# Zero-valued semaphore waits in the attention and shared-expert phases: starting counts on five semaphores and a peeled first trip

A Trainium2 kernel in raw Bass, reviewed for correctness before it was run.

## The reference

~~~python
import numpy as np
import jax
import jax.numpy as jnp
def _softmax(x, axis=-1):
    return jax.nn.softmax(x, axis=axis)
def _gelu(x):
    return jax.nn.gelu(x, approximate=True)
def _silu(x):
    return jax.nn.silu(x)
def _sigmoid(x):
    return jax.nn.sigmoid(x)
def _layernorm(x, axis=-1, eps=1e-05):
    m = jnp.mean(x, axis=axis, keepdims=True)
    v = jnp.var(x, axis=axis, keepdims=True)
    return (x - m) / jnp.sqrt(v + eps)
def _scatter_add(tgt, idx, src, axis=0):
    return tgt.at[idx].add(src)
def _segment_sum(src, seg, n):
    return jax.ops.segment_sum(src, seg, n)
kernel_name = 'mk_decoder_postln_d1_seqx_r4_3c2bed'
def setup_inputs(seed: int=0):
    np.random.seed(seed)
    _w = jnp.asarray
    def _rec_inputs():
        import jax
        import jax.numpy as jnp
        _rk = jax.random.key(seed)
        x = -0.0002928 + 1 * jax.random.normal(jax.random.fold_in(_rk, 1), (1, 2048, 256), jnp.float32)
        _lenS = 2048 - jax.random.randint(jax.random.fold_in(_rk, 7), (1,), 0, max(1, 2048 // 4) + 1, jnp.int32)
        _lenS2 = 1601 - jax.random.randint(jax.random.fold_in(_rk, 8), (1,), 0, max(1, 1601 // 4) + 1, jnp.int32)
        _ctx_1024P = jax.random.normal(jax.random.fold_in(_rk, 11), (1, 16, 256), jnp.float32)
        _ctx_1024c = jax.random.dirichlet(jax.random.fold_in(_rk, 511), 0.3 * jnp.ones((16,), jnp.float32), (1, 1601))
        _ctx_1024t = jnp.einsum('bsk,bkd->bsd', _ctx_1024c, _ctx_1024P)
        _ctx_1024t = _ctx_1024t * jax.lax.rsqrt(jnp.mean(jnp.square(_ctx_1024t)) + 1e-12) * 0.953939
        ctx_1024 = -1.39393e-06 + 0.999914 * (_ctx_1024t + 0.3 * jax.random.normal(jax.random.fold_in(_rk, 611), (1, 1601, 256), jnp.float32))
        return (x, ctx_1024)
    x, ctx_1024 = _rec_inputs()
    def _L0_attn_setup():
        import jax, jax.numpy as jnp
        import numpy as np
        B_SZ, SEQ, D_IN = (8, 1024, 256)
        STATE, HEADS = (256, 16)
        HEAD_DIM = STATE // HEADS
        LN_EPS = 1e-05
        key = jax.random.key(seed)
        ks = jax.random.split(key, 10)
        inp = {'x': jax.random.normal(ks[0], (B_SZ, SEQ, D_IN), dtype=jnp.float32), 'W_in': jax.random.normal(ks[1], (STATE, D_IN), dtype=jnp.float32) * (1.0 / np.sqrt(D_IN)), 'b_in': jnp.zeros((STATE,), dtype=jnp.float32), 'log_A': jax.random.normal(ks[2], (HEADS, HEAD_DIM), dtype=jnp.float32) * 0.1 + 0.1, 'B_p': jax.random.normal(ks[3], (HEADS, HEAD_DIM), dtype=jnp.float32) * 0.1 + 0.1, 'C_p': jax.random.normal(ks[4], (HEADS, HEAD_DIM), dtype=jnp.float32) * 0.1 + 0.1, 'W_out': jax.random.normal(ks[5], (STATE, STATE), dtype=jnp.float32) * (1.0 / np.sqrt(STATE)), 'b_out': jnp.zeros((STATE,), dtype=jnp.float32), 'gamma': jnp.ones((STATE,), dtype=jnp.float32), 'beta': jnp.zeros((STATE,), dtype=jnp.float32)}
        return inp
    _L0_attn_all = _L0_attn_setup()
    _L0_attn_in = {k: v for k, v in _L0_attn_all.items() if k in ('W_in', 'b_in', 'log_A', 'B_p', 'C_p', 'W_out', 'b_out', 'gamma', 'beta')}
    del _L0_attn_all
    def _L0_xattn_setup():
        import jax, jax.numpy as jnp
        import numpy as np
        HEADS = 8
        DIM_HEAD = 64
        DIM = 256
        CTX_DIM = 256
        HIDDEN = HEADS * DIM_HEAD
        key = jax.random.key(seed)
        ks = jax.random.split(key, 7)
        b, n, m = (2, 512, 512)
        x = jax.random.normal(ks[0], (b, n, DIM), dtype=jnp.float32)
        context = jax.random.normal(ks[1], (b, m, CTX_DIM), dtype=jnp.float32)
        Wq = jax.random.normal(ks[2], (DIM, HIDDEN), dtype=jnp.float32) * (1.0 / np.sqrt(DIM))
        Wk = jax.random.normal(ks[3], (CTX_DIM, HIDDEN), dtype=jnp.float32) * (1.0 / np.sqrt(CTX_DIM))
        Wv = jax.random.normal(ks[4], (CTX_DIM, HIDDEN), dtype=jnp.float32) * (1.0 / np.sqrt(CTX_DIM))
        Wo = jax.random.normal(ks[5], (HIDDEN, DIM), dtype=jnp.float32) * (1.0 / np.sqrt(HIDDEN))
        bo = jax.random.normal(ks[6], (DIM,), dtype=jnp.float32) * 0.01
        return {'x': x, 'context': context, 'Wq': Wq, 'Wk': Wk, 'Wv': Wv, 'Wo': Wo, 'bo': bo}
    _L0_xattn_all = _L0_xattn_setup()
    _L0_xattn_in = {k: v for k, v in _L0_xattn_all.items() if k in ('Wq', 'Wk', 'Wv', 'Wo', 'bo')}
    del _L0_xattn_all
    def _L0_ffn_setup():
        import jax, jax.numpy as jnp
        import numpy as np
        B, S, H = (2, 512, 256)
        N, F, SF, K = (16, 256, 1024, 1)
        key = jax.random.key(seed)
        ks = jax.random.split(key, 7)
        std = 0.02
        return {'hidden_states': jax.random.normal(ks[0], (B, S, H), dtype=jnp.float32), 'router_w': jax.random.normal(ks[1], (N, H), dtype=jnp.float32) * std, 'gate_up_proj': jax.random.normal(ks[2], (N, H, 2 * F), dtype=jnp.float32) * std, 'down_proj': jax.random.normal(ks[3], (N, F, H), dtype=jnp.float32) * std, 'shared_gate_w': jax.random.normal(ks[4], (SF, H), dtype=jnp.float32) * std, 'shared_up_w': jax.random.normal(ks[5], (SF, H), dtype=jnp.float32) * std, 'shared_down_w': jax.random.normal(ks[6], (H, SF), dtype=jnp.float32) * std}
    _L0_ffn_all = _L0_ffn_setup()
    _L0_ffn_in = {k: v for k, v in _L0_ffn_all.items() if k in ('router_w', 'gate_up_proj', 'down_proj', 'shared_gate_w', 'shared_up_w', 'shared_down_w')}
    del _L0_ffn_all
    return {'x': x, 'ctx_1024': ctx_1024, 'L0_attn_W_in': _L0_attn_in['W_in'], 'L0_attn_b_in': _L0_attn_in['b_in'], 'L0_attn_log_A': _L0_attn_in['log_A'], 'L0_attn_B_p': _L0_attn_in['B_p'], 'L0_attn_C_p': _L0_attn_in['C_p'], 'L0_attn_W_out': _L0_attn_in['W_out'], 'L0_attn_b_out': _L0_attn_in['b_out'], 'L0_attn_gamma': _L0_attn_in['gamma'], 'L0_attn_beta': _L0_attn_in['beta'], 'L0_xattn_Wq': _L0_xattn_in['Wq'], 'L0_xattn_Wk': _L0_xattn_in['Wk'], 'L0_xattn_Wv': _L0_xattn_in['Wv'], 'L0_xattn_Wo': _L0_xattn_in['Wo'], 'L0_xattn_bo': _L0_xattn_in['bo'], 'L0_ffn_router_w': _L0_ffn_in['router_w'], 'L0_ffn_gate_up_proj': _L0_ffn_in['gate_up_proj'], 'L0_ffn_down_proj': _L0_ffn_in['down_proj'], 'L0_ffn_shared_gate_w': _L0_ffn_in['shared_gate_w'], 'L0_ffn_shared_up_w': _L0_ffn_in['shared_up_w'], 'L0_ffn_shared_down_w': _L0_ffn_in['shared_down_w']}
def reference(x, ctx_1024, L0_attn_W_in, L0_attn_b_in, L0_attn_log_A, L0_attn_B_p, L0_attn_C_p, L0_attn_W_out, L0_attn_b_out, L0_attn_gamma, L0_attn_beta, L0_xattn_Wq, L0_xattn_Wk, L0_xattn_Wv, L0_xattn_Wo, L0_xattn_bo, L0_ffn_router_w, L0_ffn_gate_up_proj, L0_ffn_down_proj, L0_ffn_shared_gate_w, L0_ffn_shared_up_w, L0_ffn_shared_down_w):
    import jax
    import jax.numpy as jnp
    def _L0_attn_ref(x, W_in, b_in, log_A, B_p, C_p, W_out, b_out, gamma, beta):
        import jax, jax.numpy as jnp
        import numpy as np
        B_SZ, SEQ, D_IN = (8, 1024, 256)
        STATE, HEADS = (256, 16)
        HEAD_DIM = STATE // HEADS
        LN_EPS = 1e-05
        Bsz, S, _ = x.shape
        H, Dh = log_A.shape
        h = jnp.einsum('bsd,ed->bse', x, W_in) + b_in
        h = h.reshape(Bsz, S, H, Dh)
        decay = jnp.exp(-jax.nn.softplus(log_A))
        def step(s, xt):
            s = s * decay + B_p * xt
            return (s, C_p * s)
        s0 = jnp.zeros((Bsz, H, Dh), dtype=h.dtype)
        _, ys = jax.lax.scan(step, s0, jnp.swapaxes(h, 0, 1))
        y = jnp.swapaxes(ys, 0, 1).reshape(Bsz, S, H * Dh)
        out = jnp.einsum('bse,fe->bsf', y, W_out) + b_out
        mu = out.mean(-1, keepdims=True)
        var = out.var(-1, keepdims=True)
        return (out - mu) * jax.lax.rsqrt(var + LN_EPS) * gamma + beta
    def _L0_xattn_ref(x, context, Wq, Wk, Wv, Wo, bo):
        import jax, jax.numpy as jnp
        import numpy as np
        HEADS = 8
        DIM_HEAD = 64
        DIM = 256
        CTX_DIM = 256
        HIDDEN = HEADS * DIM_HEAD
        b, n, _ = x.shape
        m = context.shape[1]
        scale = DIM_HEAD ** (-0.5)
        q = (x @ Wq).reshape(b, n, HEADS, DIM_HEAD).transpose(0, 2, 1, 3)
        k = (context @ Wk).reshape(b, m, HEADS, DIM_HEAD).transpose(0, 2, 1, 3)
        v = (context @ Wv).reshape(b, m, HEADS, DIM_HEAD).transpose(0, 2, 1, 3)
        scores = jnp.einsum('bhnd,bhmd->bhnm', q, k) * scale
        attn = jax.nn.softmax(scores, axis=-1)
        out = jnp.einsum('bhnm,bhmd->bhnd', attn, v)
        out = out.transpose(0, 2, 1, 3).reshape(b, n, HIDDEN)
        return out @ Wo + bo
    def _L0_ffn_ref(hidden_states, router_w, gate_up_proj, down_proj, shared_gate_w, shared_up_w, shared_down_w):
        import jax, jax.numpy as jnp
        import numpy as np
        B, S, H = (2, 512, 256)
        N, F, SF, K = (16, 256, 1024, 1)
        b, s, h = hidden_states.shape
        hidden = hidden_states.reshape(-1, h)
        t = hidden.shape[0]
        logits = hidden @ router_w.T
        top_vals, top_idx = jax.lax.top_k(logits, K)
        scores = jnp.full_like(logits, -jnp.inf)
        scores = scores.at[jnp.arange(t)[:, None], top_idx].set(top_vals)
        scores = jax.nn.sigmoid(scores.astype(jnp.float32)).astype(hidden.dtype)
        routed_in = hidden[None, :, :] * scores.T[:, :, None]
        gate_up = jnp.einsum('nth,nhf->ntf', routed_in, gate_up_proj)
        gate, up = jnp.split(gate_up, 2, axis=-1)
        routed_out = jnp.einsum('ntf,nfh->nth', up * jax.nn.silu(gate), down_proj)
        expert_sum = routed_out.sum(axis=0)
        shared = jax.nn.silu(hidden @ shared_gate_w.T) * (hidden @ shared_up_w.T) @ shared_down_w.T
        return (shared + expert_sum).reshape(b, s, h)
    x = _layernorm(x + _L0_attn_ref(x, L0_attn_W_in, L0_attn_b_in, L0_attn_log_A, L0_attn_B_p, L0_attn_C_p, L0_attn_W_out, L0_attn_b_out, L0_attn_gamma, L0_attn_beta), axis=-1)
    x = _layernorm(x + _L0_xattn_ref(x, ctx_1024, L0_xattn_Wq, L0_xattn_Wk, L0_xattn_Wv, L0_xattn_Wo, L0_xattn_bo), axis=-1)
    x = _layernorm(x + _L0_ffn_ref(x, L0_ffn_router_w, L0_ffn_gate_up_proj, L0_ffn_down_proj, L0_ffn_shared_gate_w, L0_ffn_shared_up_w, L0_ffn_shared_down_w), axis=-1)
    return x
_drawn_inputs = setup_inputs
def setup_inputs(seed=0):
    import zlib
    import numpy as np
    out = dict(_drawn_inputs(seed))
    spreads = {'L0_attn_b_in': (0.0, 0.372),
     'L0_attn_b_out': (0.0, 0.1),
     'L0_attn_gamma': (1.0, 0.2),
     'L0_attn_beta': (0.0, 0.1)}
    factors = {'L0_attn_log_A': 8.0,
     'L0_xattn_bo': 6.315,
     'L0_ffn_router_w': 8.0,
     'L0_ffn_gate_up_proj': 8.0,
     'L0_ffn_down_proj': 8.0,
     'L0_ffn_shared_gate_w': 8.0,
     'L0_ffn_shared_up_w': 8.0,
     'L0_ffn_shared_down_w': 8.0}
    for name, (base, spread) in spreads.items():
        noise = np.random.default_rng([zlib.crc32(name.encode()), seed]).standard_normal(out[name].shape)
        drawn = base * np.exp(spread * noise) if base else spread * noise
        out[name] = jnp.asarray(drawn.astype(out[name].dtype))
    for name, factor in factors.items():
        out[name] = (out[name] * factor).astype(out[name].dtype)
    return out
~~~

## The kernel before

This version passed the check below.

Parts that the change does not touch are left out, as marked.

~~~python
from contextlib import ExitStack
import concourse.bass as bass
from concourse import mybir
F32 = mybir.dt.float32
F32R = mybir.dt.float32r
I32 = mybir.dt.int32
ALU = mybir.AluOpType
ACT = mybir.ActivationFunctionType
AX = mybir.AxisListType
P = 128
S, D = 2048, 256
TILES = S // P
DK = D // P
KEYS = 1601
KEYS_PAD = 1602
KT = (KEYS + P - 1) // P
LAST = KEYS - (KT - 1) * P
HEADS, DH = 8, 64
HID = HEADS * DH
PAIRS = HEADS // 2
QC = 512
CHUNKS = S // QC
QT = QC // P
EPS = 1e-5
KC = [(0, 402), (402, 400), (802, 400), (1202, 400)]
def before_attention(nc, io, mem):
    K1, K2, V, ident = mem["K1"], mem["K2"], mem["V"], mem["ident"]
    with ExitStack() as ctx:
        def sb(name, shape, dt=F32):
            return ctx.enter_context(nc.sbuf_tensor(name, shape, dt))
        def sem(name):
            return ctx.enter_context(nc.semaphore(name))
# ... lines 33 to 51 left out
        banks = [ctx.enter_context(nc.psum_tensor(f"bank_a{i}", [P, 512], F32)) for i in range(8)]
# ... lines 53 to 70 left out
        G = TILES // 4
# ... lines 72 to 77 left out
        def order(key, val, tr, out=None):
            n = 0
            for t in range(TILES):
                if out:
                    out(t)
                for kind, u in kv[n:n + 2]:
                    (key if kind == "k" else val)(u)
                n += 2
                if tr and t == TILES - 2:
# ... lines 87 to 160 left out
        def _(act):
# ... lines 162 to 176 left out
            def value(n):
                rows_n = P if n < KT - 1 else LAST
                act.wait_ge(p_v, n + 1)
                act.activation(V[0:rows_n, n, :], banks[6 + n % 2][0:rows_n, :], ACT.Copy).then_inc(a_v, 1)
# ... lines 181 to 193 left out
        def _(dve):
# ... lines 195 to 208 left out
            for n in range(8):
# ... lines 210 to 214 left out
                dve.tensor_tensor_scan(u, decay[:, 2, e:e + 1].to_broadcast([P, 512]), u,
                                       state[:, e, c * 512 - 1:c * 512] if c else 0.0,
                                       ALU.mult, ALU.add).then_inc(v_scan, 1)
            def key_low(n):
# ... lines 219 to 258 left out
        def _(pe):
# ... lines 260 to 292 left out
            def val(n):
                rows_n = P if n < KT - 1 else LAST
                if n >= 2:
                    pe.wait_ge(a_v, n - 1)
                for k in range(DK):
                    mm = pe.matmul(banks[6 + n % 2][0:rows_n, :], ctxT[:, k, n * P:n * P + rows_n], wv[:, k, :],
                                   start=(k == 0), stop=(k == DK - 1))
                mm.then_inc(p_v, 1)
            def transpose(t):
                pe.wait_ge(v_x1, t + 1)
                if t >= 2:
                    pe.wait_ge(a_t, t - 1)
                for k in range(DK):
                    mm = pe.transpose(banks[t % 2][:, k * P:(k + 1) * P], z[:, t, k * P:(k + 1) * P], ident[:])
                mm.then_inc(p_t, 1)
            order(key, val, transpose, out_proj)
STEP_MX = 1 + 2 * QT * len(KC)
CHUNK_MX = PAIRS * STEP_MX + 2
G_ADDS = KT - 3
RING = 4
def attention(nc, io, mem):
    K1, K2, V, ident = mem["K1"], mem["K2"], mem["V"], mem["ident"]
    with ExitStack() as ctx:
        def sb(name, shape, dt=F32):
            return ctx.enter_context(nc.sbuf_tensor(name, shape, dt))
        def sem(name):
            return ctx.enter_context(nc.semaphore(name))
        wq = sb("wq", [P, DK, HID])
        wo = sb("wo", [P, PAIRS, D])
        x1T = sb("x1T", [P, DK, QC])
        x1 = sb("x1", [P, QT, D])
        Q1 = sb("Q1", [P, 2, 2, QC], F32R)
        Q2 = sb("Q2", [P, 2, 2, QC], F32R)
        probs = sb("probs", [P, RING, 2 * QC])
# ... lines 327 to 341 left out
        st = [ctx.enter_context(nc.psum_tensor(f"st{i}", [P, 2 * QC], F32)) for i in range(2)]
        av = ctx.enter_context(nc.psum_tensor("av", [P, QC], F32))
        misc = ctx.enter_context(nc.psum_tensor("misc", [P, QC], F32))
        mx = [ctx.enter_context(nc.psum_tensor(f"mx{i}", [P, QC], F32)) for i in range(2)]
# ... lines 346 to 349 left out
        p_mx, v_mx, v_nm, p_mT, v_mT = sem("p_mx"), sem("v_mx"), sem("v_nm"), sem("p_mT"), sem("v_mT")
        p_qk = sem("p_qk")
        a_probs = sem("a_probs")
        p_pv = sem("p_pv")
        v_add, g_add = sem("v_add"), sem("g_add")
        a_av, p_sum, v_misc, v_o = sem("a_av"), sem("p_sum"), sem("v_misc"), sem("v_o")
        p_wo, v_r, v_mv3, g_rs3, v_x2 = sem("p_wo"), sem("v_r"), sem("v_mv3"), sem("g_rs3"), sem("v_x2")
        v_stats = sem("v_stats")
        s_free = sem("s_free")
        v_link3, g_link3, g_ones = sem("v_link3"), sem("g_link3"), sem("g_ones")
        def rows_of(t):
            return P if t < KT - 1 else LAST
        def mx_use(c, p, j):
            return c * CHUNK_MX + STEP_MX * (p + 1) + j
        def out_use(c, last):
            return c * CHUNK_MX + STEP_MX * (PAIRS if last else PAIRS + 1)
        def sum_use(c, p, last):
            return c * 2 * PAIRS + (2 * p + 2 - (1 if last and p == PAIRS - 1 else 0))
        def parity(p):
            return (p + 1) % 2
        block = ctx.enter_context(nc.Block())
        @block.sync
        def _(sp):
            sp.dma_start(wq[:], io["wq"].rearrange("(k p) n -> p k n", p=P)).then_inc(d_w, 16)
            sp.dma_start(x1T[:], io["x1T"].rearrange("(k p) n -> p k n", p=P)[:, :, 0:QC]).then_inc(d_x1Tc, 16)
            sp.dma_start(wo[:], io["wo"].rearrange("(k p) n -> p k n", p=P)).then_inc(d_w, 16)
            sp.dma_start(x1[:], io["x1b"].rearrange("(t p) n -> p t n", p=P)[:, 0:QT, :]).then_inc(d_x1c, 16)
            def queries(F, par, n):
                sp.wait_ge(a_hi, (F + 1) * 2)
                sp.sem_inc(s_free, 1)
                if n:
                    sp.wait_ge(p_qk, (F - 1) * KT)
                sp.sem_inc(s_free, 1)
                sp.dma_start(Q2[0:DH, par].bitcast(F32), Q1[0:DH, par].bitcast(F32)).then_inc(d_q2[par], 16)
            def maxima(F, par):
                sp.wait_ge(v_mT, F + 1)
                for h in range(2):
                    sp.dma_start(Q2[DH:DH + 1, par, h, :].bitcast(F32), mrow[QT * h:QT * h + QT, par, :].bitcast(F32)
                                 ).then_inc(d_m[par], 16)
            def chunk(c, last):
                for p in range(PAIRS):
                    F = c * PAIRS + (p + 1)
                    if not (last and p == PAIRS - 1):
                        queries(F, parity(p), True)
                    if p == PAIRS - 2 and not last:
                        sp.wait_ge(p_q, (c + 1) * PAIRS)
                        sp.sem_inc(s_free, 1)
                        sp.sem_inc(s_free, 1)
                        sp.dma_start(x1T[:], io["x1T"].rearrange("(k p) n -> p k n", p=P)[:, :, bass.ds((c + 1) * QC, QC)]
                                     ).then_inc(d_x1Tc, 16)
                    if not (last and p == PAIRS - 1):
                        maxima(F, parity(p))
                sp.wait_ge(v_x2, (c + 1) * QT)
                sp.sem_inc(s_free, 1)
                sp.dma_start(io["x2"].rearrange("(t p) n -> p t n", p=P)[:, bass.ds(c * QT, QT), :], x1[:]).then_inc(d_x2, 16)
                sp.sem_inc(s_free, 1)
                sp.wait_ge(d_x2, (c + 1) * 16)
                sp.sem_inc(s_free, 1)
                if not last:
                    sp.sem_inc(s_free, 1)
                    sp.dma_start(x1[:], io["x1b"].rearrange("(t p) n -> p t n", p=P)[:, bass.ds((c + 1) * QT, QT), :]
                                 ).then_inc(d_x1c, 16)
            queries(0, 0, False)
            maxima(0, 0)
            with sp.Fori(0, CHUNKS - 1) as c:
                chunk(c, False)
            chunk(CHUNKS - 1, True)
        @block.gpsimd
        def _(pool):
            pool.sem_inc(g_add, G_ADDS)
            pool.memset(ones[:], 1.0).then_inc(g_ones, 1)
            pool.wait_ge(g_ones, 1)
            pool.memset(mhalf3[:], -0.5).then_inc(g_ones, 1)
            pool.wait_ge(g_ones, 2)
            pool.memset(eps3[:], EPS).then_inc(g_ones, 1)
            pool.wait_ge(g_ones, 3)
            def chunk(c):
                for p in range(PAIRS):
                    for n, t in enumerate(range(3, KT)):
                        base = (c * PAIRS + p) * KT
                        r = rows_of(t)
                        pool.wait_ge(a_probs, base + (2 + t + 1))
                        if n == 0:
                            pool.wait_ge(p_sum, c * PAIRS + p)
                            first = probs[:, (p * KT + 2) % RING]
                        else:
                            first = accG[0:r]
                            pool.wait_ge(g_add, (c * PAIRS + p) * G_ADDS + (G_ADDS + n))
                        pool.tensor_tensor(accG[0:r], first, probs[0:r, (p * KT + t) % RING], ALU.add).then_inc(g_add, 1)
                pool.wait_ge(g_add, (c * PAIRS + PAIRS) * G_ADDS + G_ADDS)
                pool.wait_ge(v_mv3, (c + 1) * QT)
                pool.tensor_tensor(ve3[:], mv3[:, :, 1], eps3[:], ALU.add).then_inc(g_link3, 1)
                pool.wait_ge(g_link3, c + 1)
                pool.tensor_tensor(rstd3[:], ve3[:], mhalf3[:], ALU.pow).then_inc(g_rs3, 1)
                pool.wait_ge(g_rs3, c + 1)
            with pool.Fori(0, CHUNKS) as c:
                chunk(c)
        @block.scalar
        def _(act):
            act.sem_inc(a_probs, 2)
            def q_high(F, par, h, n):
                act.wait_ge(p_q, F + 1)
                if n and h == 0:
                    act.wait_ge(p_qk, (F - 1) * KT)
                act.activation(Q1[0:DH, par, h], mx[par][DH * h:DH * h + DH, :], ACT.Copy).then_inc(a_hi, 1)
            def exp(c, p, t):
                g = p * KT + t
                s, r = g % RING, rows_of(t)
                act.wait_ge(p_qk, c * PAIRS * KT + (g + 1))
                act.wait_ge(p_pv, c * PAIRS * KT + (g + 1))
                old = (t - RING) % KT
                if old < 2:
                    act.wait_ge(v_add, c * PAIRS + (p + 1))
                else:
                    since = p + (1 if t >= RING else 0)
                    act.wait_ge(g_add, c * PAIRS * G_ADDS + (since * G_ADDS + max(old - 2, 1)))
                act.activation(probs[0:r, s], st[g % 2][0:r, :], ACT.Exp, scale=DH ** -0.5).then_inc(a_probs, 1)
            def copy_av(c, p):
                act.wait_ge(p_pv, (c * PAIRS + (p + 1)) * KT + RING)
                act.wait_ge(v_o, c * PAIRS + p)
                act.activation(o_raw[:], av[:], ACT.Copy).then_inc(a_av, 1)
            def chunk(c, last):
                for p in range(PAIRS):
                    ahead = not (last and p == PAIRS - 1)
                    F = c * PAIRS + (p + 1)
                    for t in range(KT):
                        exp(c, p, t)
                        if t == 0 and p > 0:
                            copy_av(c, p - 1)
                        if t < 2 and ahead:
                            q_high(F, parity(p), t, True)
                copy_av(c, PAIRS - 1)
            for h in range(2):
                q_high(0, 0, h, False)
            with act.Fori(0, CHUNKS - 1) as c:
                chunk(c, False)
            chunk(CHUNKS - 1, True)
        @block.vector
        def _(dve):
            def q_low(F, par):
# ... lines 490 to 493 left out
                dve.wait_ge(v_lo, F * 2 + 2)
                dve.sem_inc(v_mx, 1)
            def piece_maxima(F, use, par):
                for u in range(2 * QT):
                    for j, (k0, kn) in enumerate(KC):
                        n = len(KC) * u + j + 1
                        dve.wait_ge(p_mx, F * (STEP_MX - 1) + n)
                        dve.tensor_reduce(mxp[:, par, u, j:j + 1], mx[(par + n) % 2][:, 0:kn], AX.X, ALU.max
                                          ).then_inc(v_mx, 1)
                dve.wait_ge(v_mx, use + STEP_MX)
                dve.tensor_reduce(nm[:, par], mxp[:, par], AX.X, ALU.max, negate=True).then_inc(v_nm, 1)
            def max_row(F, par):
                dve.wait_ge(p_mT, F + 1)
                dve.tensor_copy(mrow[:, par], misc[0:2 * QT, 0:P]).then_inc(v_mT, 1)
                dve.wait_ge(v_mT, F + 1)
                dve.sem_inc(v_misc, 1)
            def divide(c, p, last):
                S0 = c * PAIRS + p
                dve.wait_ge(p_sum, S0 + 1)
                dve.wait_ge(v_o, S0)
                dve.reciprocal(rsum[:], misc[:]).then_inc(v_misc, 1)
                dve.wait_ge(v_misc, sum_use(c, p, last) + 1)
                dve.wait_ge(a_av, S0 + 1)
                if p == 0:
                    dve.wait_ge(p_wo, c * QT)
                dve.tensor_tensor(oT[:, p], o_raw[:], rsum[:], ALU.mult).then_inc(v_o, 1)
            def chunk(c, last):
                for p in range(PAIRS):
                    ahead = not (last and p == PAIRS - 1)
                    F = c * PAIRS + (p + 1)
                    if ahead:
                        q_low(F, parity(p))
                    dve.wait_ge(a_probs, (c * PAIRS + p) * KT + 4)
                    dve.wait_ge(p_sum, c * PAIRS + p)
                    dve.tensor_tensor(accD[:], probs[:, (p * KT) % RING], probs[:, (p * KT + 1) % RING], ALU.add
                                      ).then_inc(v_add, 1)
                    if p > 0:
                        divide(c, p - 1, last)
                    if ahead:
                        piece_maxima(F, mx_use(c, p, 0), parity(p))
                        max_row(F, parity(p))
                divide(c, PAIRS - 1, last)
                for i in range(QT):
                    if i % 2 == 0:
                        dve.wait_ge(p_wo, c * QT + (i + 2))
                    if i == 0:
                        dve.wait_ge(d_x1c, (c + 1) * 16)
                    bank = mx[(out_use(0, last) + i // 2) % 2]
                    dve.tensor_tensor(x1[:, i], bank[:, (i % 2) * D:(i % 2 + 1) * D], x1[:, i], ALU.add).then_inc(v_r, 1)
                    dve.wait_ge(v_r, c * QT + (i + 1))
                    if i % 2:
                        dve.sem_inc(v_mx, 1)
                    dve.bn_stats(st6[:, i], x1[:, i]).then_inc(v_link3, 1)
                    dve.wait_ge(v_link3, c * QT + (i + 1))
                    dve.sem_inc(v_stats, 1)
                    dve.bn_aggr(mv3[:, i], st6[:, i]).then_inc(v_mv3, 1)
                dve.wait_ge(g_rs3, c + 1)
                for i in range(QT):
                    dve.tensor_scalar(x1[:, i], x1[:, i], mv3[:, i, 0:1], rstd3[:, i:i + 1], ALU.subtract, ALU.mult
                                      ).then_inc(v_x2, 1)
            q_low(0, 0)
            piece_maxima(0, 0, 0)
            max_row(0, 0)
            with dve.Fori(0, CHUNKS - 1) as c:
                chunk(c, False)
            chunk(CHUNKS - 1, True)
        @block.tensor
        def _(pe):
            pe.sem_inc(p_pv, RING)
            def q_proj(pair, par):
                for k in range(DK):
                    mm = pe.matmul(mx[par][:], wq[:, k, pair * P:(pair + 1) * P], x1T[:, k, :],
                                   start=(k == 0), stop=(k == DK - 1))
                mm.then_inc(p_q, 1)
            def max_scores(F, pair, par, use, u):
                h, i = u // QT, u % QT
                if u == 0:
                    pe.wait_ge(v_lo, F * 2 + 2)
                for j, (k0, kn) in enumerate(KC):
                    n = len(KC) * u + j + 1
                    if use is not None:
                        pe.wait_ge(v_mx, use + (n - 1))
                    elif n >= 2:
                        pe.wait_ge(v_mx, n - 1)
                    pe.matmul(mx[(par + n) % 2][:, 0:kn], Q1[:, par, h, i * P:(i + 1) * P], K1[:, 2 * pair + h, k0:k0 + kn],
                              start=True, stop=True).then_inc(p_mx, 1)
            def max_transpose(F, par, uses):
                pe.wait_ge(v_nm, F + 1)
                if uses is not None:
                    pe.wait_ge(v_misc, uses)
                pe.transpose(misc[0:2 * QT, 0:P], nm[:, par], ident[:]).then_inc(p_mT, 1)
            def scores(c, p, t):
# ... lines 586 to 588 left out
                for h in range(2):
                    pe.matmul(st[g % 2][0:r, h * QC:(h + 1) * QC], K1[:, 2 * p + h, t * P:t * P + r], Q1[:, par, h],
                              start=True, stop=False)
                if t == 0:
                    pe.wait_ge(d_q2[par], (c * 2 + (p // 2 + 1)) * 16)
                    pe.wait_ge(d_m[par], (c * 2 + (p // 2 + 1)) * 32)
                for h in range(2):
                    mm = pe.matmul(st[g % 2][0:r, h * QC:(h + 1) * QC], K2[0:DH + 1, 2 * p + h, t * P:t * P + r],
                                   Q2[0:DH + 1, par, h], start=False, stop=True)
                mm.then_inc(p_qk, 1)
            def values(c, p, t):
                g, r = p * KT + t, rows_of(t)
                pe.wait_ge(a_probs, c * PAIRS * KT + (g + 3))
                if t == 0:
                    pe.wait_ge(a_av, c * PAIRS + p)
                for h in range(2):
                    mm = pe.matmul(av[h * DH:(h + 1) * DH, :], V[0:r, t, (2 * p + h) * DH:(2 * p + h + 1) * DH],
                                   probs[0:r, g % RING, h * QC:(h + 1) * QC], start=(t == 0), stop=(t == KT - 1))
                mm.then_inc(p_pv, 1)
            def sums(c, p, last):
                S0 = c * PAIRS + p
                pe.wait_ge(v_add, S0 + 1)
                pe.wait_ge(g_add, (S0 + 2) * G_ADDS)
                pe.wait_ge(v_misc, sum_use(c, p, last))
                for n, acc in enumerate((accD, accG)):
                    for h in range(2):
                        mm = pe.matmul(misc[h * DH:(h + 1) * DH, :], ones[:], acc[:, h * QC:(h + 1) * QC],
                                       start=(n == 0), stop=(n == 1))
                mm.then_inc(p_sum, 1)
            def output(c, last):
                for end in (False, True):
                    pe.wait_ge(v_o, c * PAIRS + (PAIRS if end else PAIRS - 1))
                    for i in range(QT):
                        use = out_use(c, last) + i // 2
                        bank = mx[(out_use(0, last) + i // 2) % 2]
                        if not end and i % 2 == 0:
                            pe.wait_ge(v_mx, use - 1)
                        for p in ((PAIRS - 1,) if end else range(PAIRS - 1)):
                            mm = pe.matmul(bank[:, (i % 2) * D:(i % 2 + 1) * D], oT[:, p, i * P:(i + 1) * P], wo[:, p, :],
                                           start=(p == 0 and i % 2 == 0), stop=end, skip_group_check=True)
                        if end:
                            mm.then_inc(p_wo, 1)
            def chunk(c, last):
                for p in range(PAIRS):
                    ahead = not (last and p == PAIRS - 1)
                    F, pair, par = c * PAIRS + (p + 1), (p + 1) % PAIRS, parity(p)
                    use = mx_use(c, p, 0)
# ... lines 636 to 661 left out
            max_transpose(0, 0, None)
            with pe.Fori(0, CHUNKS - 1) as c:
                chunk(c, False)
            chunk(CHUNKS - 1, True)
EXPERTS, FE = 16, 256
SF = 1024
FK = SF // P
ETILES = TILES + EXPERTS - 1
GRID_REV, GRID_THR, GRID_J = 0, EXPERTS, EXPERTS + TILES
def route_and_share(nc, io, mem):
    base, pos, te, ident = mem["base"], mem["pos"], mem["te"], mem["ident2"]
    with ExitStack() as ctx:
        def sb(name, shape, dt=F32):
            return ctx.enter_context(nc.sbuf_tensor(name, shape, dt))
        def sem(name):
            return ctx.enter_context(nc.semaphore(name))
# ... lines 678 to 682 left out
        wu = sb("wu", [P, DK, SF])
        wd = sb("wd", [P, FK, D])
        upper = sb("upper", [P, P])
        allone = sb("allone", [P, P])
        grid = sb("grid", [P, EXPERTS + TILES + 2 * TILES])
        zero = sb("zero", [P, 4, D])
        silu = sb("silu", [P, 2, 512])
        hT = sb("hT", [P, FK, 512])
        lg = sb("lg", [P, TILES, EXPERTS])
        top = sb("top", [P, TILES])
# ... lines 693 to 704 left out
        bt = [ctx.enter_context(nc.psum_tensor(f"bt{i}", [P, 512], F32)) for i in range(2)]
        bg = [ctx.enter_context(nc.psum_tensor(f"bg{i}", [P, 512], F32)) for i in range(2)]
        bu = [ctx.enter_context(nc.psum_tensor(f"bu{i}", [P, 512], F32)) for i in range(2)]
        br = ctx.enter_context(nc.psum_tensor("br", [P, 512], F32))
        bp = ctx.enter_context(nc.psum_tensor("bp", [P, 512], F32))
# ... lines 710 to 714 left out
        a_sc, v_oh, p_px, v_pos, v_score, g_x2s = (sem("a_sc"), sem("v_oh"), sem("p_px"), sem("v_pos"),
                                                   sem("v_score"), sem("g_x2s"))
        p_gu, a_silu, v_h, p_dn, v_base = sem("p_gu"), sem("a_silu"), sem("v_h"), sem("p_dn"), sem("v_base")
        block = ctx.enter_context(nc.Block())
        @block.sync
# ... lines 720 to 746 left out
            pool.wait_ge(v_pos, 1)
            pool.wait_ge(d_zero, 16 * 2 * TILES // 4)
            for t in range(TILES):
                pool.wait_ge(g_x2s, t + 1)
                pool.indirect_dma_start(io["sorted_x"][:, :], bass.IndirectOffsetOnAxis(pos[:, t:t + 1], 0),
                                        x2s[:, t, :], None).then_inc(d_scatter, 16)
        @block.scalar
        def _(act):
            for t in range(TILES):
                act.wait_ge(p_tr, t + 1)
                act.activation(x2T[:, :, t * P:(t + 1) * P], bt[t % 2][:, 0:D].rearrange("p (k n) -> p k n", k=DK),
                               ACT.Copy).then_inc(a_tr, 1)
            act.wait_ge(v_route, 2)
            act.activation(esc[:, 0], top[:], ACT.Exp, scale=-1.0).then_inc(a_sc, 1)
            with act.Fori(0, CHUNKS) as c:
                for f in range(FK):
                    act.wait_ge(p_gu, c * FK + (f + 1))
                    act.wait_ge(v_h, c * FK + (f - 1 if f > 1 else 0))
                    act.activation(silu[:, f % 2], bg[f % 2][:], ACT.Silu).then_inc(a_silu, 1)
        @block.vector
        def _(dve):
            n_route = [0]
            def step(ins):
                n_route[0] += 1
                ins.then_inc(v_route, 1)
                dve.wait_ge(v_route, n_route[0])
            def by_tile(ap):
                return ap.unsqueeze(2).to_broadcast([P, TILES, EXPERTS])
            def by_expert(ap, n=TILES):
                return ap.unsqueeze(1).to_broadcast([P, n, EXPERTS])
            def choose():
                dve.wait_ge(p_lg, 1)
                dve.wait_ge(d_r, 64)
                step(dve.tensor_copy(lg[:], br[:, 0:TILES * EXPERTS].rearrange("p (t n) -> p t n", n=EXPERTS)))
                step(dve.tensor_reduce(top[:], lg[:], AX.X, ALU.max))
                step(dve.tensor_tensor(work[:, 0], lg[:], by_tile(top[:]), ALU.is_equal))
                step(dve.tensor_tensor(work[:, 1], work[:, 0], by_expert(grid[:, GRID_REV:GRID_REV + EXPERTS]), ALU.mult))
                step(dve.tensor_reduce(rev[:], work[:, 1], AX.X, ALU.max))
                dve.tensor_tensor(oneh[:], by_expert(grid[:, GRID_REV:GRID_REV + EXPERTS]), by_tile(rev[:]), ALU.is_equal
                                  ).then_inc(v_oh, 1)
# ... lines 787 to 816 left out
            def hidden(c, f):
                dve.wait_ge(a_silu, c * FK + (f + 1))
                dve.tensor_tensor(hT[:, f], silu[:, f % 2], bu[f % 2][:], ALU.mult).then_inc(v_h, 1)
            def residual(c):
                for i in range(QT):
                    dve.wait_ge(p_dn, c * QT + (i + 1))
                    t = c * QT + i
                    b = base[:, t] if isinstance(t, int) else base[:, bass.ds(t, 1), :].squeeze(1)
                    xx = x2[:, t] if isinstance(t, int) else x2[:, bass.ds(t, 1), :].squeeze(1)
                    dve.tensor_tensor(b, bt[i % 2][:, 0:D], xx, ALU.add).then_inc(v_base, 1)
            hidden_steps = {0: choose, 2: count, 4: place, 6: experts}
            for f in range(FK):
                if f in hidden_steps:
                    hidden_steps[f]()
                hidden(0, f)
            residual(0)
            with dve.Fori(1, CHUNKS) as c:
                for f in range(FK):
                    hidden(c, f)
                residual(c)
        @block.tensor
        def _(pe):
# ... lines 839 to 845 left out
                if t == TILES - 1:
                    mm.then_inc(p_lg, 1)
            for t in range(TILES):
                if t >= 2:
                    pe.wait_ge(a_tr, t - 1)
                for k in range(DK):
                    mm = pe.transpose(bt[t % 2][:, k * P:(k + 1) * P], x2[:, t, k * P:(k + 1) * P], ident[:])
                mm.then_inc(p_tr, 1)
                if t >= 2:
                    logits(t - 2)
            logits(TILES - 2)
            logits(TILES - 1)
            def gate_up(c, f):
                cols = slice(c * 512, (c + 1) * 512) if isinstance(c, int) else bass.ds(c * 512, 512)
                if f >= 2:
                    pe.wait_ge(v_h, c * FK + (f - 1))
                else:
                    pe.wait_ge(v_h, c * FK)
                for w, bank in ((wg, bg), (wu, bu)):
                    for k in range(DK):
                        mm = pe.matmul(bank[f % 2][:], w[:, k, f * P:(f + 1) * P], x2T[:, k, cols],
                                       start=(k == 0), stop=(k == DK - 1))
                mm.then_inc(p_gu, 1)
            def down(c):
                pe.wait_ge(v_h, (c + 1) * FK)
                for i in range(QT):
                    if i >= 2:
                        pe.wait_ge(v_base, c * QT + (i - 1))
                    else:
                        pe.wait_ge(v_base, c * QT)
                    for f in range(FK):
                        mm = pe.matmul(bt[i % 2][:, 0:D], hT[:, f, i * P:(i + 1) * P], wd[:, f, :],
                                       start=(f == 0), stop=(f == FK - 1))
                    mm.then_inc(p_dn, 1)
            pe.wait_ge(d_wg, 16)
            pe.wait_ge(d_wu, 16)
            pe.wait_ge(g_zero, 2)
            for f in range(FK):
                gate_up(0, f)
                if f == 1:
                    pe.wait_ge(v_oh, 1)
                    pe.matmul(bp[:, 0:256], upper[:], oneh[:].rearrange("p t n -> p (t n)"), start=True, stop=True)
                    pe.matmul(bp[:, 256:512], allone[:], oneh[:].rearrange("p t n -> p (t n)"), start=True, stop=True
                              ).then_inc(p_px, 1)
            pe.wait_ge(d_wd, 16)
            down(0)
            with pe.Fori(1, CHUNKS) as c:
                for f in range(FK):
                    gate_up(c, f)
                down(c)
UNROLL = 3
def experts(nc, io, mem):
    base, pos, te, ident = mem["base"], mem["pos"], mem["te"], mem["ident2"]
    with ExitStack() as ctx:
        def sb(name, shape, dt=F32):
            return ctx.enter_context(nc.sbuf_tensor(name, shape, dt))
        def sem(name):
            return ctx.enter_context(nc.semaphore(name))
# ... lines 904 to 918 left out
        bx = ctx.enter_context(nc.psum_tensor("bx", [P, 512], F32))
        bgu = [ctx.enter_context(nc.psum_tensor(f"bgu{i}", [P, 512], F32)) for i in range(UNROLL)]
        bh = ctx.enter_context(nc.psum_tensor("bh", [P, 512], F32))
        by = [ctx.enter_context(nc.psum_tensor(f"by{i}", [P, 512], F32)) for i in range(UNROLL)]
# ... lines 923 to 936 left out
        def _(sp):
# ... lines 938 to 945 left out
            for r in range(UNROLL):
                load(r, r)
            with sp.Fori(0, (ETILES - 1) // UNROLL - 1) as i:
                for r in range(UNROLL):
                    sp.wait_ge(p_y, i * UNROLL + (r + 1))
                    sp.sem_inc(s_turn, 1)
                    load(i * UNROLL + (r + UNROLL), r)
            sp.wait_ge(p_y, ETILES - UNROLL)
# ... lines 954 to 960 left out
        def _(pool):
# ... lines 962 to 966 left out
            def store(j, r):
                pool.wait_ge(v_y, j + 1)
                pool.sem_inc(g_c4, 1)
                pool.dma_start(y_rows[:, bass.ds(j, 1), :].squeeze(1), ysb[:, r]).then_inc(d_y[r], 16)
            with pool.Fori(0, (ETILES - 1) // UNROLL) as i:
                for r in range(UNROLL):
                    store(i * UNROLL + r, r)
# ... lines 974 to 985 left out
        def _(act):
# ... lines 987 to 994 left out
            gate(0, 0)
            with act.Fori(0, (ETILES - 1) // UNROLL - 1) as i:
                for n in range(UNROLL):
                    copy_x(i * UNROLL + (n + 2), (2 + n) % UNROLL)
# ... lines 999 to 1004 left out
        def _(dve):
# ... lines 1006 to 1011 left out
            def copy_y(j, r, stored):
                dve.wait_ge(p_y, j + 1)
                if stored is not None:
                    dve.wait_ge(d_y[r], stored)
                dve.tensor_copy(ysb[:, r], by[r][:, 0:D]).then_inc(v_y, 1)
            product(0, 0)
            for j in range(1, 1 + UNROLL):
                copy_h(j - 1, (j - 1) % UNROLL)
                product(j, j % UNROLL)
                copy_y(j - 1, (j - 1) % UNROLL, None)
            with dve.Fori(1, (ETILES - 1) // UNROLL) as i:
                for n in range(UNROLL):
                    j = i * UNROLL + (1 + n)
# ... lines 1025 to 1044 left out
        def _(pe):
            def transpose_x(j, r, landed):
                pe.wait_ge(d_xs[r], landed)
                if not (isinstance(j, int) and j == 0):
                    pe.wait_ge(a_x, j)
                for k in range(DK):
# ... lines 1051 to 1058 left out
            def transpose_h(j, r):
                pe.wait_ge(v_hh, j + 1)
                if not (isinstance(j, int) and j == 0):
                    pe.wait_ge(v_hT, j)
                for k in range(DK):
                    mm = pe.transpose(bh[:, k * P:(k + 1) * P], h[:, r, k * P:(k + 1) * P], ident[:])
                mm.then_inc(p_h, 1)
            def down(j, r, landed):
                pe.wait_ge(d_wdn[r], landed)
                pe.wait_ge(v_hT, j + 1)
                if not (isinstance(j, int) and j < UNROLL):
                    pe.wait_ge(v_y, j - (UNROLL - 1))
                for k in range(DK):
                    mm = pe.matmul(by[r][:, 0:D], hTt[:, r, k * P:(k + 1) * P], wdn[:, r, k, :], start=(k == 0), stop=(k == DK - 1))
                mm.then_inc(p_y, 1)
            def slot(j, n, i):
                r0, r1, r2 = n, (n + 1) % UNROLL, (n + 2) % UNROLL
                t0, t1, t2 = i + 1, i + 1 + (n + 1) // UNROLL, i + 1 + (n + 2) // UNROLL
                if not (isinstance(j, int) and j == ETILES - 1):
                    transpose_x(j + 1, r2, t2 * 16)
                transpose_h(j - 1, r0)
# ... lines 1080 to 1084 left out
            for n in range(UNROLL):
                slot(1 + n, n, 0)
            with pe.Fori(1, (ETILES - 1) // UNROLL - 1) as i:
                for n in range(UNROLL):
                    slot(i * UNROLL + (1 + n), n, i)
# ... lines 1090 to 1094 left out
def program(nc, io, stages=3):
    with ExitStack() as ctx:
        mem = {}
        for name, shape, dt in (("K1", [P, HEADS, KEYS_PAD], F32R), ("K2", [P, HEADS, KEYS_PAD], F32R),
                                ("V", [P, KT, HID], F32), ("ident", [P, P], F32)):
            mem[name] = ctx.enter_context(nc.sbuf_tensor(name, shape, dt))
# ... lines 1101 to 1103 left out
    if stages > 2:
        with ExitStack() as ctx:
            mem = {"base": ctx.enter_context(nc.sbuf_tensor("base", [P, TILES, D], F32)),
                   "ident2": ctx.enter_context(nc.sbuf_tensor("ident2", [P, P], F32)),
                   "pos": ctx.enter_context(nc.sbuf_tensor("pos", [P, TILES], mybir.dt.uint32)),
                   "te": ctx.enter_context(nc.sbuf_tensor("te", [P, 2 * TILES], I32))}
            route_and_share(nc, io, mem)
            experts(nc, io, mem)
_SCRATCH = {"x1b": (S, D), "x1T": (D, S), "x2": (S, D), "sorted_x": (2 * S, D), "sorted_y": (ETILES * P, D)}
def kernel(x, ctx_1024, L0_attn_W_in, L0_attn_b_in, L0_attn_log_A, L0_attn_B_p, L0_attn_C_p, L0_attn_W_out,
           L0_attn_b_out, L0_attn_gamma, L0_attn_beta, L0_xattn_Wq, L0_xattn_Wk, L0_xattn_Wv, L0_xattn_Wo,
           L0_xattn_bo, L0_ffn_router_w, L0_ffn_gate_up_proj, L0_ffn_down_proj, L0_ffn_shared_gate_w,
           L0_ffn_shared_up_w, L0_ffn_shared_down_w):
    import numpy as np
    import concourse.bacc as bacc
    from concourse.bass_utils import run_bass_kernel_spmd
    ctx_rows = ctx_1024[0]
    host = {
# ... lines 1122 to 1130 left out
        "grid": np.tile(np.concatenate([EXPERTS - np.arange(EXPERTS), P * np.arange(TILES), np.arange(2 * TILES)]
# ... lines 1132 to 1135 left out
    for name, a in host.items():
        a = np.ascontiguousarray(a)
        arrays["in_" + name] = a
        io[name] = nc.dram_tensor("in_" + name, a.shape, mybir.dt.from_np(a.dtype), kind="ExternalInput").ap()
    for name, shape in _SCRATCH.items():
        io[name] = nc.dram_tensor("scratch_" + name, shape, F32, kind="Internal").ap()
    io["out"] = nc.dram_tensor("out_0", (S, D), F32, kind="ExternalOutput").ap()
# ... lines 1143 to 1146 left out
~~~

## The change

The change removes every wait whose threshold is zero on the first trip of a loop. In `attention`, five semaphores (`p_qk`, `p_sum`, `p_wo`, `a_av`, `v_o`) get a starting count `SEED = 1` from the engine that later increments them, and every wait on them rises by the same amount. In `route_and_share`, the scalar engine's gate loop is split into `gates(0)` and a loop from 1. The tensor engine's `gate_up` and `down` skip the wait that the first chunk does not need. Data movement and arithmetic stay as they were.

~~~diff
--- before.py
+++ after.py
@@ -308,8 +308,9 @@
             order(key, val, transpose, out_proj)
 STEP_MX = 1 + 2 * QT * len(KC)
 CHUNK_MX = PAIRS * STEP_MX + 2
 G_ADDS = KT - 3
+SEED = 1
 RING = 4
 def attention(nc, io, mem):
     K1, K2, V, ident = mem["K1"], mem["K2"], mem["V"], mem["ident"]
     with ExitStack() as ctx:
@@ -377,9 +378,9 @@
             def queries(F, par, n):
                 sp.wait_ge(a_hi, (F + 1) * 2)
                 sp.sem_inc(s_free, 1)
                 if n:
-                    sp.wait_ge(p_qk, (F - 1) * KT)
+                    sp.wait_ge(p_qk, SEED + (F - 1) * KT)
                 sp.sem_inc(s_free, 1)
                 sp.dma_start(Q2[0:DH, par].bitcast(F32), Q1[0:DH, par].bitcast(F32)).then_inc(d_q2[par], 16)
             def maxima(F, par):
                 sp.wait_ge(v_mT, F + 1)
@@ -429,9 +430,9 @@
                         base = (c * PAIRS + p) * KT
                         r = rows_of(t)
                         pool.wait_ge(a_probs, base + (2 + t + 1))
                         if n == 0:
-                            pool.wait_ge(p_sum, c * PAIRS + p)
+                            pool.wait_ge(p_sum, SEED + c * PAIRS + p)
                             first = probs[:, (p * KT + 2) % RING]
                         else:
                             first = accG[0:r]
                             pool.wait_ge(g_add, (c * PAIRS + p) * G_ADDS + (G_ADDS + n))
@@ -446,17 +447,18 @@
                 chunk(c)
         @block.scalar
         def _(act):
             act.sem_inc(a_probs, 2)
+            act.sem_inc(a_av, SEED)
             def q_high(F, par, h, n):
                 act.wait_ge(p_q, F + 1)
                 if n and h == 0:
-                    act.wait_ge(p_qk, (F - 1) * KT)
+                    act.wait_ge(p_qk, SEED + (F - 1) * KT)
                 act.activation(Q1[0:DH, par, h], mx[par][DH * h:DH * h + DH, :], ACT.Copy).then_inc(a_hi, 1)
             def exp(c, p, t):
                 g = p * KT + t
                 s, r = g % RING, rows_of(t)
-                act.wait_ge(p_qk, c * PAIRS * KT + (g + 1))
+                act.wait_ge(p_qk, SEED + c * PAIRS * KT + (g + 1))
                 act.wait_ge(p_pv, c * PAIRS * KT + (g + 1))
                 old = (t - RING) % KT
                 if old < 2:
                     act.wait_ge(v_add, c * PAIRS + (p + 1))
@@ -465,9 +467,9 @@
                     act.wait_ge(g_add, c * PAIRS * G_ADDS + (since * G_ADDS + max(old - 2, 1)))
                 act.activation(probs[0:r, s], st[g % 2][0:r, :], ACT.Exp, scale=DH ** -0.5).then_inc(a_probs, 1)
             def copy_av(c, p):
                 act.wait_ge(p_pv, (c * PAIRS + (p + 1)) * KT + RING)
-                act.wait_ge(v_o, c * PAIRS + p)
+                act.wait_ge(v_o, SEED + c * PAIRS + p)
                 act.activation(o_raw[:], av[:], ACT.Copy).then_inc(a_av, 1)
             def chunk(c, last):
                 for p in range(PAIRS):
                     ahead = not (last and p == PAIRS - 1)
@@ -508,24 +510,24 @@
                 dve.wait_ge(v_mT, F + 1)
                 dve.sem_inc(v_misc, 1)
             def divide(c, p, last):
                 S0 = c * PAIRS + p
-                dve.wait_ge(p_sum, S0 + 1)
-                dve.wait_ge(v_o, S0)
+                dve.wait_ge(p_sum, SEED + S0 + 1)
+                dve.wait_ge(v_o, SEED + S0)
                 dve.reciprocal(rsum[:], misc[:]).then_inc(v_misc, 1)
                 dve.wait_ge(v_misc, sum_use(c, p, last) + 1)
-                dve.wait_ge(a_av, S0 + 1)
+                dve.wait_ge(a_av, SEED + S0 + 1)
                 if p == 0:
-                    dve.wait_ge(p_wo, c * QT)
+                    dve.wait_ge(p_wo, SEED + c * QT)
                 dve.tensor_tensor(oT[:, p], o_raw[:], rsum[:], ALU.mult).then_inc(v_o, 1)
             def chunk(c, last):
                 for p in range(PAIRS):
                     ahead = not (last and p == PAIRS - 1)
                     F = c * PAIRS + (p + 1)
                     if ahead:
                         q_low(F, parity(p))
                     dve.wait_ge(a_probs, (c * PAIRS + p) * KT + 4)
-                    dve.wait_ge(p_sum, c * PAIRS + p)
+                    dve.wait_ge(p_sum, SEED + c * PAIRS + p)
                     dve.tensor_tensor(accD[:], probs[:, (p * KT) % RING], probs[:, (p * KT + 1) % RING], ALU.add
                                       ).then_inc(v_add, 1)
                     if p > 0:
                         divide(c, p - 1, last)
@@ -534,9 +536,9 @@
                         max_row(F, parity(p))
                 divide(c, PAIRS - 1, last)
                 for i in range(QT):
                     if i % 2 == 0:
-                        dve.wait_ge(p_wo, c * QT + (i + 2))
+                        dve.wait_ge(p_wo, SEED + c * QT + (i + 2))
                     if i == 0:
                         dve.wait_ge(d_x1c, (c + 1) * 16)
                     bank = mx[(out_use(0, last) + i // 2) % 2]
                     dve.tensor_tensor(x1[:, i], bank[:, (i % 2) * D:(i % 2 + 1) * D], x1[:, i], ALU.add).then_inc(v_r, 1)
@@ -550,8 +552,9 @@
                 dve.wait_ge(g_rs3, c + 1)
                 for i in range(QT):
                     dve.tensor_scalar(x1[:, i], x1[:, i], mv3[:, i, 0:1], rstd3[:, i:i + 1], ALU.subtract, ALU.mult
                                       ).then_inc(v_x2, 1)
+            dve.sem_inc(v_o, SEED)
             q_low(0, 0)
             piece_maxima(0, 0, 0)
             max_row(0, 0)
             with dve.Fori(0, CHUNKS - 1) as c:
@@ -559,8 +562,10 @@
             chunk(CHUNKS - 1, True)
         @block.tensor
         def _(pe):
             pe.sem_inc(p_pv, RING)
+            for begun in (p_qk, p_sum, p_wo):
+                pe.sem_inc(begun, SEED)
             def q_proj(pair, par):
                 for k in range(DK):
                     mm = pe.matmul(mx[par][:], wq[:, k, pair * P:(pair + 1) * P], x1T[:, k, :],
                                    start=(k == 0), stop=(k == DK - 1))
@@ -599,9 +604,9 @@
             def values(c, p, t):
                 g, r = p * KT + t, rows_of(t)
                 pe.wait_ge(a_probs, c * PAIRS * KT + (g + 3))
                 if t == 0:
-                    pe.wait_ge(a_av, c * PAIRS + p)
+                    pe.wait_ge(a_av, SEED + c * PAIRS + p)
                 for h in range(2):
                     mm = pe.matmul(av[h * DH:(h + 1) * DH, :], V[0:r, t, (2 * p + h) * DH:(2 * p + h + 1) * DH],
                                    probs[0:r, g % RING, h * QC:(h + 1) * QC], start=(t == 0), stop=(t == KT - 1))
                 mm.then_inc(p_pv, 1)
@@ -616,9 +621,9 @@
                                        start=(n == 0), stop=(n == 1))
                 mm.then_inc(p_sum, 1)
             def output(c, last):
                 for end in (False, True):
-                    pe.wait_ge(v_o, c * PAIRS + (PAIRS if end else PAIRS - 1))
+                    pe.wait_ge(v_o, SEED + c * PAIRS + (PAIRS if end else PAIRS - 1))
                     for i in range(QT):
                         use = out_use(c, last) + i // 2
                         bank = mx[(out_use(0, last) + i // 2) % 2]
                         if not end and i % 2 == 0:
@@ -757,13 +762,17 @@
                 act.activation(x2T[:, :, t * P:(t + 1) * P], bt[t % 2][:, 0:D].rearrange("p (k n) -> p k n", k=DK),
                                ACT.Copy).then_inc(a_tr, 1)
             act.wait_ge(v_route, 2)
             act.activation(esc[:, 0], top[:], ACT.Exp, scale=-1.0).then_inc(a_sc, 1)
-            with act.Fori(0, CHUNKS) as c:
+            def gates(c):
                 for f in range(FK):
                     act.wait_ge(p_gu, c * FK + (f + 1))
-                    act.wait_ge(v_h, c * FK + (f - 1 if f > 1 else 0))
+                    if f > 1 or not isinstance(c, int):
+                        act.wait_ge(v_h, c * FK + max(f - 1, 0))
                     act.activation(silu[:, f % 2], bg[f % 2][:], ACT.Silu).then_inc(a_silu, 1)
+            gates(0)
+            with act.Fori(1, CHUNKS) as c:
+                gates(c)
         @block.vector
         def _(dve):
             n_route = [0]
             def step(ins):
@@ -856,24 +865,20 @@
             logits(TILES - 2)
             logits(TILES - 1)
             def gate_up(c, f):
                 cols = slice(c * 512, (c + 1) * 512) if isinstance(c, int) else bass.ds(c * 512, 512)
-                if f >= 2:
-                    pe.wait_ge(v_h, c * FK + (f - 1))
-                else:
-                    pe.wait_ge(v_h, c * FK)
+                if f >= 2 or not isinstance(c, int):
+                    pe.wait_ge(v_h, c * FK + max(f - 1, 0))
                 for w, bank in ((wg, bg), (wu, bu)):
                     for k in range(DK):
                         mm = pe.matmul(bank[f % 2][:], w[:, k, f * P:(f + 1) * P], x2T[:, k, cols],
                                        start=(k == 0), stop=(k == DK - 1))
                 mm.then_inc(p_gu, 1)
             def down(c):
                 pe.wait_ge(v_h, (c + 1) * FK)
                 for i in range(QT):
-                    if i >= 2:
-                        pe.wait_ge(v_base, c * QT + (i - 1))
-                    else:
-                        pe.wait_ge(v_base, c * QT)
+                    if i >= 2 or not isinstance(c, int):
+                        pe.wait_ge(v_base, c * QT + max(i - 1, 0))
                     for f in range(FK):
                         mm = pe.matmul(bt[i % 2][:, 0:D], hT[:, f, i * P:(i + 1) * P], wd[:, f, :],
                                        start=(f == 0), stop=(f == FK - 1))
                     mm.then_inc(p_dn, 1)
~~~

## The check

The check is the build for the chip, then a run in the instruction-level simulator with its race detector on. The run must end, and the outputs must be finite and agree with the reference within bounds. The ways it can end:

A. it passes
B. a data race: two accesses to the same memory (SBUF, PSUM or DRAM) that nothing orders, a PSUM bank conflict among them
C. a semaphore race: a wait that different increments can meet, or an increment or clear that is not ordered with a wait and can change what the wait sees
D. deadlock or hang: instructions wait on each other for ever, whether the build finds the cycle, the simulator stops, or the run times out
E. NaN or inf turns up in an output or on the way
F. wrong values: finite, but they differ from the reference by more than the check allows
G. a read of memory that was never written or still holds another tile's data, or an access out of bounds
H. the build refuses the kernel: no space, an operand or instruction that the hardware rules do not allow, or a check of the builder such as low-precision accumulation
I. the chip stops the program with an error

## The review, before the run

**Seeded semaphores, one by one.** The main risk is a wait that was not raised, which would release one event early, or a raised wait without a seed, which would hang.

- `p_qk`: the tensor engine seeds it in `for begun in (p_qk, p_sum, p_wo)`. The visible waits are in `queries`, `q_high` and `exp`, and all three carry `SEED`. For F=1 the first two need 1+0=1, which the seed meets. For F=2 they need 1+13, so pair 0 must have all 13 score tiles done before parity 0 of Q1/Q2 is rewritten. `exp` with c=0, g=0 needs 2, the seed plus the first real `p_qk`.
- `p_sum`: the pool wait at `n == 0`, the wait before `accD`, and `divide` are all raised. `divide` for S0=0 needs 2, so the first `sums` must finish before `reciprocal` reads `misc`.
- `p_wo`: `divide` at p=0 needs 1+4c and the residual needs 1+4c+(i+2). On c=1, `oT` is rewritten only after all four output tiles of chunk 0 (1+4=5).
- `a_av`: seeded by `act.sem_inc(a_av, SEED)`. `divide` needs S0+2, and `values` at t=0 needs 1+4c+p. The second pair therefore starts writing `av` only after `copy_av` of the first.
- `v_o`: seeded by `dve.sem_inc(v_o, SEED)` ahead of `q_low(0, 0)`. `copy_av`, `divide` and both halves of `output` are raised. `output` needs 1+4c+3 and then 1+4c+4, the same events as before.

**Who increments.** Each seed comes from the engine that owns the later increments, ahead of its real work and behind no wait. A wait for 1 can be met only by the seed, because the owner's next increment follows in its own program order. The passing version already did this with `pe.sem_inc(p_pv, RING)`, `act.sem_inc(a_probs, 2)` and `pool.sem_inc(g_add, G_ADDS)`. No seed sits behind another engine's wait, so no new cycle forms.

**Q1 low half.** The body of `q_low` is partly hidden. The DVE write of the low half must follow the scalar engine's high half, and `q_high` waits on `p_qk` with the raised value.

**Scalar gate loop.** `max(f - 1, 0)` gives 0, 0, 1, …, 6 for f=0…7, as the old expression did. In `gates(0)` f=0 and f=1 take no wait, and both `silu` slots are fresh. From c=1 the waits at f=0 and f=1 are 8c, which covers the last readers of both slots. `gates(0)` plus `Fori(1, CHUNKS)` gives 8+24=32 increments of `a_silu`, matching `hidden`.

**Tensor engine.** `gate_up` keeps `c * FK` for f<2 when c is a loop register and f-1 otherwise. At c=0 only waits for 0 vanish. `down` behaves likewise with `v_base`: c=1, i=0 waits for 4, i=2 for 5. The first use of `bt` in `down(0)` never relied on `v_base >= 0`, since that ordered nothing.

**Buffers, layouts, numerics.** No operand, address, start/stop flag or dtype changes. Counts stay small: `p_qk` ends at 1+16·13=209.

**Build.** `SEED + c * PAIRS * KT` puts a Python integer on the left of a loop expression, while visible older code puts the expression first. This needs reflected addition, which an expression type with ordinary arithmetic should offer. `isinstance(c, int)` was already used to separate loop registers in `gate_up`.

**Least trusted place.** The least certain code is the hidden part of the tensor engine's `chunk` and `scores`. A wait there on a seeded semaphore would now release one event early. Three of the buffers already have visible waits: `av` by `a_av`, `misc` by `v_misc`, the `mx` banks by `v_mx`. For these three nothing calls for another.

Chances: A 91%, B 2%, C 2%, D 1%, E 0.3%, F 0.5%, G 0.2%, H 2.5%, I 0.5%.

Forecast: A

## The result

The version passed the check.

## Which parts matter

Each of these was run through the same check:

- the change without its part at lines 433 to 453 (from `pool.wait_ge(p_sum, c * PAIRS + p)`) of the kernel before: deadlocked ("DeadlockException: Deadlock detected! / simulate(): machine quiescent with 22 timeline(s) still parked — deadlock: /   core 0 I-1117: parked on SemWait { wait: SyncWait { sync_type: semaphore, id: 156, ant_name: Some("a_probs"), wait_mode: sem_ge_reg, wait_value: None, wait_reg: Some("Pool_tmp_1114") }, receive_overhead_ns: 8 }")
- the change without its part at lines 458 to 518 (from `act.wait_ge(p_qk, c * PAIRS * KT + (g + 1))`) of the kernel before: read memory that it had not written, or went out of bounds ("RuntimeError: Attempt to read data for psum tensor st0 (id: 9) accessed memory that's potentially conflicting with /   - bank_a0 (line 52, ")
- the change without its part at lines 761 to 875 (from `with act.Fori(0, CHUNKS) as c:`) of the kernel before: passed the check

## Why

Two slips could have broken the attention part: a raised wait whose semaphore has no starting count, or a seeded semaphore with a wait left at its old value. The runs with a part left out show one of each.

**The missing `a_av` seed hangs.** Lines 433 to 453 of the kernel before hold three changes: the pool wait on `p_sum`, the seed `act.sem_inc(a_av, SEED)`, and the `p_qk` wait in `q_high`. Without them the run deadlocked, and the missing seed accounts for it.

- In the tensor engine's code, `pe.wait_ge(a_av, SEED + c * PAIRS + p)` stands before `mm.then_inc(p_pv, 1)` in `values`. At c=0, p=0, t=0 it asks for 1.
- In the scalar engine's code, `exp(0, 0, 4)` stands before the first `copy_av`, which is called only at p=1 after that pair's first `exp`. `exp(0, 0, 4)` needs `p_pv` at 5, and the seed gives 4.
- So the tensor engine waits for an `a_av` increment that the scalar engine issues only after `exp(0, 0, 4)`, and that call waits for the tensor engine's first `p_pv`.
- `a_probs` can then reach at most 2+2=4: the tensor engine stops after two score tiles, and `exp(0, 0, 2)` needs `p_qk` at 4. The pool's wait at t=3 asks for 6. The message names a Pool wait on `a_probs`, which agrees. It does not print which add that is.

With the seed, the first `values` passes. The second pair asks for 2, the seed plus the first `copy_av`, so `av` is not overwritten before it is copied.

**An unraised wait releases early.** Lines 458 to 518 hold the `p_qk` wait in `exp`, the `v_o` wait in `copy_av`, and four waits in `divide`. Without them the simulator refused a read of `st0` that conflicts with `bank_a0`.

The old wait in `exp(0, 0, 0)` asks for `p_qk` at 1, and the seed alone meets that. Its other waits are already met: `p_pv` is seeded with 4 against 1. For `g_add`, `old` is (0-4)%13=9, so the threshold is 7 against a seed of 10. Nothing else holds the activation back from `st[0]` before the first score matmul. With `SEED + c * PAIRS * KT + (g + 1)` the threshold is 2, the seed plus one finished score tile.

**The other seeded semaphores keep the same event by count.**
- `p_sum`: `divide` at S0=0 asks for 2, so the first `sums` precedes `reciprocal`.
- `v_o`: the first half of `output` at c=0 asks for 4, the seed plus three products.
- `p_wo`: at c=1, p=0 `divide` asks for 5, the seed plus four output tiles.

**The shared-expert part.** Without it the version also passed, so the check does not depend on it. Counts are unchanged: `gates(0)` and three loop trips give 32 gate activations. `max(f - 1, 0)` repeats the old thresholds wherever a wait remains, and only waits for 0 disappear.

**Not settled.** The two failing runs stopped at their first fault, so the other waits in each part have no run of their own. These were not run on their own: an unraised `p_sum` wait in the pool, an unraised `q_high`, `copy_av` or `divide` wait, and a missing seed on `p_qk`, `p_sum`, `p_wo` or `v_o`. The kernel before also passed, so no run shows a benefit from removing zero-valued waits.

## On a chip

A simulator pass leaves open how these waits behave under real engine timing: the Trainium skill's page on PSUM says that two engines on one bank and quadrant at once raise an error on the chip and can corrupt data. The seeds are added by `sem_inc`, so every raised threshold also assumes that each semaphore starts at zero; the printed lines show no clear of them, and no chip run is shown.

## The review in hindsight

The forecast was right. The deciding step was naming both failure modes at the start, "a wait that was not raised, which would release one event early, or a raised wait without a seed, which would hang", and then checking all five semaphores for seed, owner and waits. The two failing runs show exactly these modes.

The count "`exp` with c=0, g=0 needs 2, the seed plus the first real `p_qk`" lies on the line whose omission accounts for the refused read of `st0`. The note that each seed sits "behind no wait" correctly excluded a new cycle through a seed.

One small gap concerns `down(0)`. The review says its first use of `bt` never relied on `v_base >= 0`, but it does not name what does order that use. One printed line that does is `pe.wait_ge(v_h, (c + 1) * FK)`: the hidden products behind it follow the gate activations, which stand after the scalar engine's copies out of `bt`. The change leaves this alone, so the conclusion stands.

The build concern about `SEED + c * PAIRS * KT` was fairly kept small, and the pass closed it.

## What to carry to other kernels

When a semaphore is given a starting count, list every wait on it in every engine and check that each rises by the same amount. One wait left behind can be met by the seed alone, as the read of `st0` showed. Then check that each seed is really issued, because raised waits without it can close a cycle, as the run without the `a_av` seed showed. Work out the first trip with numbers, including the other waits on the same instruction, to see whether anything else would hold it back.
